# A change to a kernel

A Trainium2 kernel in Tile for eight cores. Each change is traced through the code before it is run; then its result is given, and at the end why.

## The inputs

From the reference program:

~~~python
kernel_name = 'mk_xattn_ffn_d1_seqx_r4_061976'
~~~

The reference program's inputs, by name, type and shape, before any split over the cores:

~~~text
x: bfloat16 [8, 256, 512]
ctx_2048: bfloat16 [8, 256, 512]
L0_xattn_Wq: bfloat16 [512, 512]
L0_xattn_Wk: bfloat16 [128, 512]
L0_xattn_Wv: bfloat16 [128, 512]
L0_xattn_Wfc: bfloat16 [512, 512]
L0_xattn_bfc: bfloat16 [512]
L0_ffn_gate_weight: bfloat16 [8, 512]
L0_ffn_gate_w: bfloat16 [8, 352, 512]
L0_ffn_up_w: bfloat16 [8, 352, 512]
L0_ffn_down_w: bfloat16 [8, 512, 352]
L0_ffn_sh_gate_w: bfloat16 [704, 512]
L0_ffn_sh_up_w: bfloat16 [704, 512]
L0_ffn_sh_down_w: bfloat16 [512, 704]
~~~

## The kernel

This version passes the check below.

~~~python
from contextlib import ExitStack
import concourse.bass as bass
import concourse.tile as tile
from concourse import mybir
from concourse.libnrt import PhysicalAddress, get_dma_mask_from_physical, logical_to_physical_core_id
from concourse.masks import make_identity
from concourse.kernels.custom_comms.operand import DstId, remote_transfer
BF = mybir.dt.bfloat16
F32 = mybir.dt.float32
ALU = mybir.AluOpType
ACT = mybir.ActivationFunctionType
AX = mybir.AxisListType
ENG = mybir.EngineType
GROUPS = [list(range(8))]
ALL = ("core_a", "core_b", "hbm")
P = 128
FC = [(0, 128), (128, 128), (256, 96)]
OVER = 1e34
VMAX = 1e3
SHIFT = 45.0
NK = 32
LIMIT = 128
PIECES = [(0, 1, 4, 0, 2), (1, 4, 8, 0, 1), (2, 4, 8, 1, 2)]
def input_shard_spec():
    return {
        "x": (ALL, None, None),
        "ctx_2048": (ALL, None, None),
        "L0_ffn_gate_w": (ALL, None, None),
        "L0_ffn_up_w": (ALL, None, None),
        "L0_ffn_down_w": (ALL, None, None),
        "L0_ffn_sh_gate_w": (ALL, None),
        "L0_ffn_sh_up_w": (ALL, None),
        "L0_ffn_sh_down_w": (None, ALL),
    }
def _mask(arm, r):
    first = arm.logical - arm.logical % 8
    src, dst = (logical_to_physical_core_id(first + i, arm.node_id_4, trn_type="TRN2") for i in (r, 0))
    return src, dst, get_dma_mask_from_physical(src, dst)
def kernel(tc: tile.TileContext, ins: dict, outs: list) -> None:
    nc = tc.nc
    out = outs[0]
    x, ctx = ins["x"], ins["ctx_2048"]
    V, S, G, T = nc.vector, nc.scalar, nc.gpsimd, nc.tensor
    ORDERED = {ENG.PE, ENG.DVE, ENG.Activation}
    with ExitStack() as es:
        big = es.enter_context(tc.sbuf_pool(name="big", bufs=1))
        work = es.enter_context(tc.sbuf_pool(name="work", bufs=2))
        sEp = es.enter_context(tc.sbuf_pool(name="sE", bufs=8))
        stage = es.enter_context(tc.sbuf_pool(name="stage", bufs=1))
        st0_cm = tc.sbuf_pool(name="st0", bufs=1)
        st0 = st0_cm.__enter__()
        xs = big.tile([P, 2, 512], BF, name="xs")
        cs = st0.tile([P, 2, 512], BF, name="cs")
        wk = st0.tile([P, 512], BF, name="wk")
        wq = st0.tile([P, 4, 512], BF, name="wq")
        rx = big.tile([P, 8192], BF, name="rx")
        every = rx[:].rearrange("p (r t d) -> p r t d", r=8, t=2)
        wfc = rx[:, 0:2048].rearrange("p (a d) -> p a d", a=4)
        gw = rx[:, 2048:3584].rearrange("p (a d) -> p a d", a=3)
        uw = rx[:, 3584:5120].rearrange("p (a d) -> p a d", a=3)
        dw = rx[:, 5120:6528].rearrange("p (a d) -> p a d", a=4)
        sg = stage.tile([88, 512], BF, name="sg")
        su = stage.tile([88, 512], BF, name="su")
        sd = rx[:, 6528:6880].rearrange("p (a d) -> p a d", a=4)
        wv = rx[:, 6880:7392]
        bfcB = rx[:, 7392:7904]
        bfc = stage.tile([1, 512], BF, name="bfc")
        rw = stage.tile([8, 512], BF, name="rw")
        wqr = ins["L0_xattn_Wq"].rearrange("(a p) d -> p a d", p=P)
        nc.sync.dma_start(out=xs[:], in_=x[0].rearrange("(t p) d -> p t d", p=P))
        nc.scalar.dma_start(out=wk[:], in_=ins["L0_xattn_Wk"][:, :])
        nc.scalar.dma_start(out=cs[:], in_=ctx[0].rearrange("(t p) d -> p t d", p=P))
        nc.sync.dma_start(out=wq[:, 0:2], in_=wqr[:, 0:2])
        nc.sync.dma_start(out=wq[:, 2:4], in_=wqr[:, 2:4])
        nc.sync.dma_start(out=wv, in_=ins["L0_xattn_Wv"][:, :])
        nc.sync.dma_start(out=sg[:], in_=ins["L0_ffn_sh_gate_w"][:, :])
        nc.sync.dma_start(out=su[:], in_=ins["L0_ffn_sh_up_w"][:, :])
        nc.sync.dma_start(out=sd, in_=ins["L0_ffn_sh_down_w"].rearrange("(a p) f -> p a f", p=P))
        for wt_, nm in ((gw, "L0_ffn_gate_w"), (uw, "L0_ffn_up_w")):
            nc.sync.dma_start(out=wt_[:, 0:2, :], in_=ins[nm][0, 0:256].rearrange("(a p) d -> p a d", p=P))
        nc.sync.dma_start(out=dw, in_=ins["L0_ffn_down_w"][0].rearrange("(a p) f -> p a f", p=P))
        for wt_, nm in ((gw, "L0_ffn_gate_w"), (uw, "L0_ffn_up_w")):
            nc.sync.dma_start(out=wt_[:96, 2, :], in_=ins[nm][0, 256:352])
        nc.sync.dma_start(out=wfc, in_=ins["L0_xattn_Wfc"].rearrange("(a p) d -> p a d", p=P))
        nc.sync.dma_start(out=rw[:], in_=ins["L0_ffn_gate_weight"][:, :])
        nc.sync.dma_start(out=bfc[:], in_=ins["L0_xattn_bfc"][:].unsqueeze(0))
        nc.sync.dma_start(out=bfcB, in_=ins["L0_xattn_bfc"][:].partition_broadcast(P))
        dummy = st0.tile([P, 512], BF, name="dummy")
        identt = big.tile([P, P], BF, name="ident")
        ident = identt[:]
        Kp = big.tile([P, 8, 256], BF, name="Kp")
        KB = big.tile([P, 8, 4, NK], BF, name="KB")
        Qaug = big.tile([P, 2, 32, 32], BF, name="Qaug")
        selK = st0.tile([P, 8, 4, 32], BF, name="selK")
        shA = stage.tile([P, 1216], BF, name="shA")
        exA = [stage.tile([P, 8 * fn + 512], BF, name=f"exA{j}") for j, (f0, fn) in enumerate(FC)]
        V1 = big.tile([P, 2, 8, 17], BF, name="V1")
        nhalf = big.tile([P, 1], F32, name="nhalf")
        biasK = big.tile([P, 1], F32, name="biasK")
        shift = big.tile([P, 1], F32, name="shift")
        V.memset(dummy[:], 0.0)
        make_identity(nc, ident)
        G.memset(nhalf[:], -0.5)
        G.memset(shift[:], -SHIFT)
        G.memset(selK[:].rearrange("p a b c -> p (a b c)").bitcast(F32), 0.0)
        G.memset(Qaug[:].rearrange("p a b c -> p (a b c)").bitcast(F32), 0.0)
        ln = {}
        def ln_stats(src, t, name):
            st = work.tile([P, 6], F32, name=name + "st")
            mv = work.tile([P, 2], F32, name=name + "mv")
            ve = work.tile([P, 1], F32, name=name + "ve")
            rs = work.tile([P, 1], F32, name=name + "rs")
            ln[name, t] = (mv, rs)
            V.bn_stats(out=st[:], in_=src)
            yield
            V.bn_aggr(out=mv[:], in_=st[:])
            yield
            V.tensor_scalar_add(ve[:], mv[:, 1:2], 1e-5)
            G.tensor_tensor(out=rs[:], in0=ve[:], in1=nhalf[:], op=ALU.pow)
        def evac(o, i, eng, scale=None):
            if eng == "v":
                if scale is None:
                    V.tensor_copy(o, i)
                else:
                    V.tensor_scalar_mul(o, i, scale)
            elif scale is None:
                S.copy(o, i)
            else:
                S.mul(o, i, scale)
        xn = st0.tile([P, 2, 512], BF, name="xn")
        xnT = st0.tile([P, 4, 256], BF, name="xnT")
        cT = stage.tile([P, 4, 256], BF, name="cT")
        wkT = st0.tile([P, 4, P], BF, name="wkT")
        wvT = stage.tile([P, 4, P], BF, name="wvT")
        wqT = st0.tile([P, 4, 512], BF, name="wqT")
        kT = st0.tile([P, 256], BF, name="kT")
        wfcT = big.tile([P, 4, 512], BF, name="wfcT")
        rwT = big.tile([P, 4, 8], BF, name="rwT")
        a_sh = big.tile([P, 8, 1216], BF, name="a_sh")
        a_ex = [big.tile([P, 8, 8 * fn + 512], BF, name=f"a_ex{j}") for j, (f0, fn) in enumerate(FC)]
        QM0 = big.tile([P, 2, 8, 128], BF, name="QM0")
        cc_cm = tc.collective(replica_groups=GROUPS, sems=4,
                              shared_outs=[a_sh[:], a_ex[0][:], a_ex[1][:], a_ex[2][:]])
        cc = cc_cm.__enter__()
        sems = cc.sems
        def bcast(i, dst, src):
            inc = cc.remote_dma_broadcast_einops(dst, src, remote_sem=sems[i], repeat="R p f -> S p R f")
            cc.wait_inc(sems[i], inc, acquire=[dst])
        def tr4(pool, src, dst, n_in=P, n_out=P, eng="v", scale=None, name="ptr"):
            pt = pool.tile([P, 4, 128], BF, name=name)
            for k in range(4):
                T.transpose(pt[:n_out, k, 0:n_in], src(k), identt[:n_in, 0:n_in])
            yield
            evac(dst, pt[:n_out, :, 0:n_in], eng, scale)
        def run(g):
            for _ in g:
                pass
        def rows(w, *idx):
            return lambda k: w[idx + (slice(k * 128, (k + 1) * 128),)]
        def qtr(pool, t, c0, n, dst, name="pf", eng="v"):
            pt = pool.tile([P, 4, 128], BF, name=name)
            for c in range(n):
                T.transpose(pt[:, c, :], Qaug[:, t, 4 * (c0 + c):4 * (c0 + c) + 4, :].rearrange("p h s -> p (h s)"), ident)
            yield
            evac(dst, pt[:, 0:n, :], eng)
        with tc.psum_pool(name="ps0", bufs=3) as ps0, tc.psum_pool(name="psj", bufs=4) as psj, \
                tc.psum_pool(name="psd", bufs=1) as psd, tc.manual_schedule(engines=ORDERED):
            pd = psd.tile([P, 512], F32, name="pd")
            for _ in range(7):
                T.matmul(pd[:], dummy[:, 0:128], dummy[:], start=True, stop=True)
            V.memset(KB[:], 0.0)
            g0, g1 = ln_stats(xs[:, 0, :], 0, "ln1"), ln_stats(xs[:, 1, :], 1, "ln1")
            next(g0), next(g1)
            tk = tr4(ps0, rows(wk, slice(None)), wkT[:])
            next(tk)
            next(g0), next(g1)
            run(g0)
            V.tensor_copy(selK[:, :, :, 0:16], ident.rearrange("p (c d) -> p c d", c=8).unsqueeze(2).to_broadcast([P, 8, 4, 16]))
            run(tk)
            run(g1)
            tc0 = tr4(ps0, rows(cs, slice(None), 0), cT[:, :, 0:128], eng="a")
            tc1 = tr4(ps0, rows(cs, slice(None), 1), cT[:, :, 128:256])
            next(tc0), next(tc1)
            run(tc0), run(tc1)
            V.tensor_reduce(out=biasK[:], in_=ident.rearrange("p (r s) -> p r s", s=32)[:, :, 16],
                            op=ALU.add, axis=AX.X, negate=True)
            V.tensor_scalar(xn[:, 0, :], xs[:, 0, :], ln["ln1", 0][0][:, 0:1], ln["ln1", 0][1][:], ALU.subtract, ALU.mult)
            tq = [tr4(ps0, rows(wq, slice(None), a), wqT[:, :, a * 128:(a + 1) * 128], eng="aava"[a]) for a in range(4)]
            next(tq[0])
            kps = psj.tile([P, 512], F32, name="pj")
            for k in range(4):
                T.matmul(kps[:, 0:256], wkT[:, k, :], cT[:, k, :], start=(k == 0), stop=(k == 3))
            run(tq[0])
            V.tensor_copy(kT[:], kps[:, 0:256])
            next(tq[1])
            V.tensor_scalar(xn[:, 1, :], xs[:, 1, :], ln["ln1", 1][0][:, 0:1], ln["ln1", 1][1][:], ALU.subtract, ALU.mult)
            run(tq[1])
            tx = [tr4(ps0, rows(xn, slice(None), t), xnT[:, :, t * 128:(t + 1) * 128], eng="v") for t in range(2)]
            next(tx[0])
            run(tx[0])
            def kproj(i):
                kp2 = psj.tile([P, 2, 256], F32, name="pj")
                for j in range(2):
                    T.matmul(kp2[:, j, :], selK[:, 2 * i + j, :, :].rearrange("p r s -> p (r s)"), kT[:], start=True, stop=True)
                if i % 2:
                    V.tensor_scalar_add(Kp[:, 2 * i:2 * i + 2, :], kp2[:], biasK[:])
                else:
                    S.activation(Kp[:, 2 * i:2 * i + 2, :], kp2[:], ACT.Identity, bias=biasK[:])
            kproj(0)
            next(tq[2])
            kproj(1)
            next(tq[3])
            run(tq[3])
            run(tq[2])
            kproj(2)
            kproj(3)
            for r in range(4):
                sl = slice(32 * r, 32 * r + 32)
                V.tensor_copy(KB[sl, :, r, :], Kp[sl, :, 0:NK])
            next(tx[1])
            run(tx[1])
            def qproj(t, eng):
                qps = psj.tile([P, 512], F32, name="pj")
                for k in range(4):
                    T.matmul(qps[:], xnT[:, k, t * 128:(t + 1) * 128], wqT[:, k, :], start=(k == 0), stop=(k == 3))
                evac(Qaug[:, t, :, 0:16], qps[:].rearrange("p (h d) -> p h d", d=16), eng)
            qproj(0, "a")
            run(qtr(ps0, 0, 0, 4, QM0[:, 0, 0:4, :], name="ptr"))
            qproj(1, "a")
            run(qtr(ps0, 0, 4, 4, QM0[:, 0, 4:8, :], name="ptr"))
        G.memset(V1[:], 1.0)
        G.memset(shA[:, 704:1216].bitcast(F32), 0.0)
        G.memset(exA[2][:, 768:1280].bitcast(F32), 0.0)
        st0_cm.__exit__(None, None, None)
        mid = es.enter_context(tc.sbuf_pool(name="mid", bufs=1))
        sA = es.enter_context(tc.sbuf_pool(name="sA", bufs=2))
        onesm = mid.tile([P, P], BF, name="onesm")
        ltri = mid.tile([P, P], BF, name="ltri")
        iotai = mid.tile([P, P], mybir.dt.int32, name="iotai")
        iota1 = mid.tile([P, P], BF, name="iota1")
        iota8 = mid.tile([P, 8], F32, name="iota8")
        gsb = mid.tile([P, 2, 8], F32, name="gsb")
        att = mid.tile([P, 2, 512], BF, name="att")
        attT = mid.tile([P, 4, 256], BF, name="attT")
        xsT = mid.tile([P, 4, 256], BF, name="xsT")
        xb = mid.tile([P, 2, 512], F32, name="xb")
        x1 = mid.tile([P, 2, 512], F32, name="x1")
        h = mid.tile([P, 2, 512], BF, name="h")
        hT = mid.tile([P, 4, 256], BF, name="hT")
        oh = mid.tile([P, 2, 8, P], BF, name="oh")
        ohT = mid.tile([P, 8, 2, P], BF, name="ohT")
        wg = mid.tile([P, 2, 4, 8], BF, name="wg")
        wg32 = mid.tile([P, 4, 8], F32, name="wg32")
        bfcT = mid.tile([P, 4], BF, name="bfcT")
        L0 = mid.tile([P, 2, 8], F32, name="L0")
        nsg = mid.tile([P, 8], F32, name="nsg")
        wt = mid.tile([P, 2, 8], BF, name="wt")
        Mb = mid.tile([P, 2, 8], BF, name="Mb")
        ws = mid.tile([P, 8], F32, name="ws")
        cnt = mid.tile([P, 9], mybir.dt.int32, name="cnt")
        vmx = mid.tile([P, 1], F32, name="vmx")
        over = mid.tile([P, 5], BF, name="over")
        smx = mid.tile([P, 5], F32, name="smx")
        fin = mid.tile([P, 2, 512], BF, name="fin")
        def tables():
            G.memset(onesm[:], 1.0)
            G.memset(ltri[:], 1.0)
            G.affine_select(out=ltri[:], in_=ltri[:], compare_op=ALU.is_gt, fill=0.0, base=0, pattern=[[1, P]], channel_multiplier=-1)
            G.iota(iotai[:], [[1, P]], base=0, channel_multiplier=0)
            G.tensor_scalar_add(iota1[:], iotai[:], 1.0)
            G.tensor_copy(iota8[:], iotai[:, 0:8])
            G.memset(gsb[:], -3e38)
            for t in range(2):
                G.tensor_tensor(out=xb[:, t, :], in0=xs[:, t, :], in1=bfcB, op=ALU.add)
            G.memset(rx[:, 7904:8192].bitcast(F32), 0.0)
            for c0 in (3072, 4608):
                G.memset(rx[96:128, c0:c0 + 512].bitcast(F32), 0.0)
        def f_v(pool, t):
            vps = pool.tile([P, 512], F32, name="pf")
            for k in range(4):
                T.matmul(vps[:, 0:128], cT[:, k, t * 128:(t + 1) * 128], wvT[:, k, :], start=(k == 0), stop=(k == 3))
            yield
            evac(V1[:, t, :, 0:16], vps[:, 0:128].rearrange("p (g d) -> p g d", g=8), "v")
        shv = shA[:, 0:704].rearrange("p (k f) -> p k f", k=4)
        def f_sd(pool):
            yield from tr4(pool, lambda k: sd[:, k, :], shA[:88, 704:1216].rearrange("p (k f) -> p k f", k=4),
                           n_out=88, eng="a", scale=0.5, name="pf")
            bcast(0, a_sh[:], shA[:])
            tables()
        fills = [lambda p: tr4(p, rows(wv, slice(None)), wvT[:], eng="a", name="pf"),
                 lambda p: f_v(p, 0), lambda p: f_v(p, 1),
                 lambda p: tr4(p, rows(sg, slice(None)), shv[:, :, 0:88], n_in=88, eng="a", name="pf"),
                 lambda p: tr4(p, rows(su, slice(None)), shv[:, :, 88:176], n_in=88, eng="v", name="pf"), f_sd]
        def f_gate(pool, j, fn, w, off, eng):
            v = exA[j][:, 0:8 * fn].rearrange("p (k w f) -> p k w f", k=4, w=2)
            return tr4(pool, lambda k: w[:fn, j, k * 128:(k + 1) * 128], v[:, :, off, :], n_in=fn, eng=eng, name="pf")
        def f_down(pool, j, f0, fn):
            yield from tr4(pool, lambda k: dw[:, k, f0:f0 + fn],
                           exA[j][:fn, 8 * fn:8 * fn + 512].rearrange("p (k f) -> p k f", k=4), n_out=fn, eng="v", scale=0.5, name="pf")
            bcast(1 + j, a_ex[j][:], exA[j][:])
        for j, (f0, fn) in enumerate(FC):
            fills += [lambda p, j=j, fn=fn: f_gate(p, j, fn, gw, 0, "a"), lambda p, j=j, fn=fn: f_gate(p, j, fn, uw, 1, "v"),
                      lambda p, j=j, f0=f0, fn=fn: f_down(p, j, f0, fn)]
        def f_bfcT(pool):
            pt = pool.tile([P, 512], F32, name="pf")
            for k in range(4):
                T.matmul(pt[:, k:k + 1], bfc[0:1, k * 128:(k + 1) * 128], onesm[0:1, 0:1], start=True, stop=True)
            yield
            evac(bfcT[:], pt[:, 0:4], "v")
        def f_wg(pool):
            pt = pool.tile([P, 512], F32, name="pf")
            ptv = pt[:, 0:32].rearrange("p (i e) -> p i e", i=4)
            for i in range(4):
                for a in range(4):
                    T.matmul(ptv[:, i, :], wfc[:, a, i * 128:(i + 1) * 128], rwT[:, a, :], start=(a == 0), stop=(a == 3))
            yield
            V.tensor_copy(wg32[:], ptv)
            G.tensor_copy(wg[:, 0], wg32[:])
            G.tensor_tensor(out=wg[:, 1], in0=wg32[:], in1=wg[:, 0], op=ALU.subtract)
        def f_L0(pool):
            pt = pool.tile([P, 512], F32, name="pf")
            for k in range(4):
                T.matmul(pt[:, 16:24], onesm[:], rwT[:, k, :], start=(k == 0), stop=(k == 3))
            for t in range(2):
                for k in range(4):
                    T.matmul(pt[:, 8 * t:8 * t + 8], xsT[:, k, t * 128:(t + 1) * 128], rwT[:, k, :], start=(k == 0), stop=False)
                for k in range(4):
                    T.matmul(pt[:, 8 * t:8 * t + 8], bfcT[:, k:k + 1].to_broadcast([P, P]), rwT[:, k, :], start=False, stop=(k == 3))
            yield
            V.tensor_copy(L0[:], pt[:, 0:16].rearrange("p (t e) -> p t e", t=2))
            V.tensor_scalar_mul(nsg[:], pt[:, 16:24], -1.0)
        fills += [lambda p, a=a: tr4(p, rows(wfc, slice(None), a), wfcT[:, :, a * 128:(a + 1) * 128], eng="vavv"[a], name="pf") for a in range(4)]
        fills += [lambda p: tr4(p, rows(rw, slice(None)), rwT[:], n_in=8, eng="v", name="pf"), f_bfcT,
                  lambda p: tr4(p, rows(xs, slice(None), 0), xsT[:, :, 0:128], eng="a", name="pf"),
                  lambda p: tr4(p, rows(xs, slice(None), 1), xsT[:, :, 128:256], eng="v", name="pf"), f_wg, f_L0]
        def chain_a(t, pool, name, eng):
            ta = tr4(pool, rows(att, slice(None), t), attT[:, :, t * 128:(t + 1) * 128], eng=eng, name=name)
            next(ta)
            run(ta)
            yield
            pp = pool.tile([P, 512], F32, name=name)
            for k in range(4):
                T.matmul(pp[:], attT[:, k, t * 128:(t + 1) * 128], wfcT[:, k, :], start=(k == 0), stop=(k == 3))
            lg = pool.tile([P, 512], F32, name=name)
            for k in range(4):
                for p in range(2):
                    T.matmul(lg[:, 0:8], attT[:, k, t * 128:(t + 1) * 128], wg[:, p, k, :],
                             start=(k == 0 and p == 0), stop=(k == 3 and p == 1))
            yield
            V.tensor_tensor(out=x1[:, t, :], in0=pp[:], in1=xb[:, t, :], op=ALU.add)
            z1 = work.tile([P, 8], F32, name="z1")
            V.tensor_tensor(out=z1[:], in0=lg[:, 0:8], in1=L0[:, t, :], op=ALU.add)
            yield
            yield from ln_stats(x1[:, t, :], t, "ln2")
            mv, rs = ln["ln2", t]
            z = work.tile([P, 8], F32, name="z")
            ln["z", t] = z
            V.scalar_tensor_tensor(out=z[:], in0=nsg[:], scalar=mv[:, 0:1], in1=z1[:], op0=ALU.mult, op1=ALU.add)
        def make_h(t, eng):
            mv, rs = ln["ln2", t]
            eng.tensor_scalar(h[:, t, :], x1[:, t, :], mv[:, 0:1], rs[:], ALU.subtract, ALU.mult)
        def chain_b(t):
            mv, rs = ln["ln2", t]
            z = ln["z", t]
            V.tensor_reduce(out=gsb[:, t, 0:4], in_=z[:].rearrange("p (g e) -> p g e", e=2), op=ALU.max, axis=AX.X)
            yield
            g8 = work.tile([P, 8], F32, name="g8")
            V.max(out=g8[:], in_=gsb[:, t, :])
            yield
            pen = work.tile([P, 4], F32, name="pen")
            V.tensor_scalar(pen[:], gsb[:, t, 0:4], g8[:, 1:2], -1e30, ALU.is_lt, ALU.mult)
            le = work.tile([P, 8], F32, name="le")
            V.tensor_scalar(le[:], z[:], g8[:, 0:1], rs[:], ALU.subtract, ALU.mult)
            ex = work.tile([P, 8], F32, name="ex")
            sm = work.tile([P, 1], F32, name="sm")
            S.activation(ex[:], le[:], ACT.Exp, accum_out=sm[:])
            yield
            me = work.tile([P, 8], F32, name="me")
            V.tensor_tensor(out=me[:].rearrange("p (g e) -> p g e", e=2), in0=z[:].rearrange("p (g e) -> p g e", e=2),
                            in1=pen[:].unsqueeze(2).to_broadcast([P, 4, 2]), op=ALU.add)
            yield
            M = work.tile([P, 8], F32, name="Ma")
            for i in range(2):
                m8 = work.tile([P, 8], F32, name=f"m8{i}")
                V.max(out=m8[:], in_=me[:])
                yield
                ix = work.tile([P, 8], mybir.dt.uint32, name=f"ix{i}")
                V.max_index(out=ix[:], in_max=m8[:], in_values=me[:])
                yield
                ixf = work.tile([P, 1], F32, name=f"ixf{i}")
                V.tensor_copy(ixf[:], ix[:, 0:1])
                yield
                if i == 0:
                    V.tensor_scalar(M[:], iota8[:], ixf[:], None, ALU.is_equal)
                    rsm = work.tile([P, 1], F32, name="rsm")
                    V.reciprocal(rsm[:], sm[:])
                    yield
                    me2 = work.tile([P, 8], F32, name="me2")
                    V.scalar_tensor_tensor(out=me2[:], in0=M[:], scalar=-2e30, in1=me[:], op0=ALU.mult, op1=ALU.add)
                    me = me2
                    yield
                else:
                    V.scalar_tensor_tensor(out=Mb[:, t, :], in0=iota8[:], scalar=ixf[:], in1=M[:], op0=ALU.is_equal, op1=ALU.add)
                    yield
            V.scalar_tensor_tensor(out=wt[:, t, :], in0=ex[:], scalar=rsm[:], in1=Mb[:, t, :], op0=ALU.mult, op1=ALU.mult)
        def rank(t, pool, name):
            rk = pool.tile([P, 512], F32, name=name)
            if t == 1:
                T.matmul(rk[:, 0:8], onesm[:], Mb[:, 0, :], start=True, stop=False)
            T.matmul(rk[:, 0:8], ltri[:], Mb[:, t, :], start=(t == 0), stop=True)
            if t == 1:
                for u in range(2):
                    T.matmul(rk[:, 8:16], onesm[:], Mb[:, u, :], start=(u == 0), stop=(u == 1))
                T.matmul(rk[:, 16:21], onesm[:], over[:], start=True, stop=True)
            yield
            rp = work.tile([P, 8], BF, name="rp")
            V.scalar_tensor_tensor(out=rp[:], in0=rk[:, 0:8], scalar=1.0, in1=Mb[:, t, :], op0=ALU.add, op1=ALU.mult)
            if t == 1:
                V.tensor_scalar(cnt[:, 0:8], rk[:, 8:16], 1.0, 128.0, ALU.max, ALU.min)
                V.tensor_reduce(out=cnt[:, 8:9], in_=rk[:, 8:21], op=ALU.max, axis=AX.X)
            yield rp
        def onehot(t, rp, e0, e1, eng):
            eng.tensor_tensor(out=oh[:, t, e0:e1], in0=iota1[:].unsqueeze(1).to_broadcast([P, e1 - e0, P]),
                              in1=rp[:, e0:e1].unsqueeze(2).to_broadcast([P, e1 - e0, P]), op=ALU.is_equal)
        def ohT4(t, half, pool, name, eng):
            pt = pool.tile([P, 4, 128], BF, name=name)
            for e in range(4):
                T.transpose(pt[:, e, :], oh[:, t, 4 * half + e, :], ident)
            yield
            evac(ohT[:, 4 * half:4 * half + 4, t, :], pt[:], eng)
        with tc.psum_pool(name="psS", bufs=1) as psS, tc.psum_pool(name="psT", bufs=1) as psT,                 tc.psum_pool(name="psO", bufs=1) as psO, tc.psum_pool(name="psF", bufs=2) as psF,                 tc.manual_schedule(engines=ORDERED):
            Es, ovs, QM1 = {}, {}, {}
            def stA(i):
                t, c = divmod(2 * i, 8)
                sp = psS.tile([P, 2, 4, NK], F32, name="sp")
                for j in range(2):
                    T.matmul(sp[:, j], QM0[:, t, c + j, :], KB[:, c + j], start=True, stop=True)
                V.reduce_max(out=Qaug[:, t, 4 * c:4 * c + 8, 16], in_=sp[:].rearrange("p j r k -> p (j r) k"), axis=AX.X)
            def stB(i):
                t, c = divmod(2 * i, 8)
                QM1[i] = work.tile([P, 2, 128], BF, name="QM1", bufs=3)
                return qtr(psF, t, c, 2, QM1[i][:])
            def stC(i, half):
                t, c = divmod(2 * i, 8)
                sts = [psT.tile([P, 2, 2, 128], F32, name=f"st{2 * half + rr}") for rr in range(2)]
                for j in range(2):
                    for kt in range(2):
                        for rr in range(2):
                            sl = slice(32 * (2 * half + rr), 32 * (2 * half + rr) + 32)
                            T.matmul(sts[rr][:, j, kt, :], Kp[sl, c + j, kt * 128:(kt + 1) * 128], QM1[i][sl, j, :],
                                     start=True, stop=True)
                for rr in range(2):
                    E = sEp.tile([P, 2, 2, 128], BF, name="E")
                    S.activation(E[:], sts[rr][:], ACT.Exp, scale=0.25, bias=shift[:])
                    Es[i, half, rr] = E
            def stD(i, half):
                t, c = divmod(2 * i, 8)
                if c % 4 == 0 and half == 0:
                    ovs[i // 2] = psO.tile([P, 16, 17], F32, name="ov")
                ov = ovs[i // 2]
                for rr in range(2):
                    E = Es.pop((i, half, rr))
                    for j in range(2):
                        for kt in range(2):
                            T.matmul(ov[:, 4 * ((c + j) % 4) + 2 * half + rr, :], E[:, j, kt, :], V1[:, kt, c + j, :],
                                     start=(kt == 0), stop=(kt == 1))
                if c % 4 == 2 and half == 1:
                    rc = work.tile([P, 16], F32, name="rc")
                    V.reciprocal(rc[:], ov[:, :, 16])
                    V.tensor_reduce(out=smx[:, i // 2:i // 2 + 1], in_=ov[:, :, 16], op=ALU.max, axis=AX.X)
                    V.tensor_tensor(out=att[:, t, (c // 4) * 256:(c // 4) * 256 + 256].rearrange("p (h d) -> p h d", d=16),
                                    in0=ov[:, :, 0:16], in1=rc[:].unsqueeze(2).to_broadcast([P, 16, 16]), op=ALU.mult)
            def tile0():
                ca = chain_a(0, psF, "pf", "a")
                next(ca)
                yield
                next(ca)
                next(ca)
                yield
                yield from ca
                yield
                make_h(0, G)
                yield from chain_b(0)
                yield
                r = rank(0, psF, "pf")
                next(r)
                yield
                rp = next(r)
                onehot(0, rp, 0, 8, V)
                yield
                th = tr4(psF, rows(h, slice(None), 0), hT[:, :, 0:128], eng="a", name="pf")
                next(th)
                yield
                run(th)
                yield
                for half in range(2):
                    to = ohT4(0, half, psF, "pf", "va"[half])
                    next(to)
                    yield
                    run(to)
            c0 = tile0()
            plan = {0: 5, 1: 5, 2: 5, 3: 6, 4: 6}
            extra = {1: [lambda p: qtr(p, 1, 0, 4, QM0[:, 1, 0:4, :])], 2: [lambda p: qtr(p, 1, 4, 4, QM0[:, 1, 4:8, :], eng="a")]}
            for i in range(8 + 2):
                todo = list(extra.get(i, []))
                todo += [fills.pop(0) for _ in range(plan.get(i, 0)) if fills]
                def slot(n=3, i=i, todo=todo):
                    if todo:
                        run(todo.pop(0)(psF))
                    elif i >= 6:
                        for _ in range(n):
                            next(c0, None)
                if i < 8:
                    stA(i)
                slot()
                if 0 <= i - 1 < 8:
                    stC(i - 1, 0)
                if 0 <= i - 2 < 8:
                    stD(i - 2, 1)
                slot()
                slot()
                if i < 8:
                    b = stB(i)
                    next(b)
                if 0 <= i - 1 < 8:
                    stC(i - 1, 1)
                if i < 8:
                    run(b)
                slot()
                if 0 <= i - 1 < 8:
                    stD(i - 1, 0)
                slot()
                while todo:
                    slot()
            assert not fills
            run(c0)
        cc_cm.__exit__(None, None, None)
        def silu_mul(b, n, fn):
            gv, uv = (x_[:fn, 0:n * P] for x_ in b)
            th = sA.tile([P, 512], F32, name="th")
            S.activation(th[:fn, 0:n * P], gv, ACT.Tanh, scale=0.5)
            yield
            sl = sA.tile([P, 512], F32, name="sl")
            V.scalar_tensor_tensor(out=sl[:fn, 0:n * P], in0=th[:fn, 0:n * P], scalar=1.0, in1=gv, op0=ALU.add, op1=ALU.mult)
            a = sA.tile([P, 512], BF, name="a", bufs=3)
            V.tensor_tensor(out=a[:fn, 0:n * P], in0=uv, in1=sl[:fn, 0:n * P], op=ALU.mult)
            yield a
        cc = es.enter_context(tc.collective(replica_groups=GROUPS, sems=3, shared_outs=[every]))
        with tc.psum_pool(name="psA", bufs=1) as psA, tc.psum_pool(name="psY", bufs=2) as psY, \
                tc.psum_pool(name="psG", bufs=1) as psG, tc.manual_schedule(engines=ORDERED):
            acc = [psA.tile([P, 512], F32, name=f"acc{t}") for t in range(2)]
            gu = [[psG.tile([P, 512], F32, name=f"gu{b}{w}") for w in range(2)] for b in range(2)]
            started = [False, False]
            turn = [0]
            def banks():
                turn[0] += 1
                return gu[turn[0] % 2]
            def shared_gu(t, g):
                b = banks()
                for r in range(4):
                    for w in range(2):
                        for k in range(4):
                            c0 = k * 176 + w * 88
                            T.matmul(b[w][:88, r * 128:(r + 1) * 128], a_sh[:, 4 * g + r, c0:c0 + 88], hT[:, k, t * 128:(t + 1) * 128],
                                     start=(k == 0), stop=(k == 3))
                return silu_mul(b, 4, 88)
            def to_acc(t, lhsT, rhs, last=False):
                T.matmul(acc[t][:], lhsT, rhs, start=not started[t], stop=last)
                started[t] = True
            def shared_down(t, g, a):
                for r in range(4):
                    to_acc(t, a[:88, r * 128:(r + 1) * 128], a_sh[:88, 4 * g + r, 704:1216])
            def wslot():
                pw = psY.tile([P, 512], F32, name="py")
                for e in range(8):
                    for t in range(2):
                        T.matmul(pw[:, e:e + 1], oh[:, t, e, :], wt[:, t, e:e + 1], start=(t == 0), stop=(t == 1))
                yield
                V.tensor_copy(ws[:], pw[:, 0:8])
            def gather(e):
                hg = psY.tile([P, 4, 128], F32, name="py")
                for k in range(4):
                    for t in range(2):
                        T.matmul(hg[:, k, :], h[:, t, k * 128:(k + 1) * 128], oh[:, t, e, :], start=(t == 0), stop=(t == 1))
                yield
                hs = sA.tile([P, 4, 128], BF, name="hs", bufs=3)
                evac(hs[:], hg[:], "a")
                yield hs
            def expert_gu(e, hs, sr):
                b = banks()
                for j, (f0, fn) in enumerate(FC):
                    for w in range(2):
                        for k in range(4):
                            c0 = k * 2 * fn + w * fn
                            T.matmul(b[w][:, j * 128:(j + 1) * 128].shape_from_register(sr[e]), a_ex[j][:, e, c0:c0 + P],
                                     hs[:, k, :].shape_from_register(sr[e]), start=(k == 0), stop=(k == 3))
                return silu_mul(b, 3, P)
            def expert_down(e, a):
                y = psY.tile([P, 512], F32, name="py")
                for j, (f0, fn) in enumerate(FC):
                    T.matmul(y[:], a[:fn, j * 128:(j + 1) * 128], a_ex[j][:fn, e, 8 * fn:8 * fn + 512], start=(j == 0), stop=(j == 2))
                yield
                ys = sA.tile([P, 512], BF, name="ys")
                S.activation(ys[:], y[:], ACT.Copy, scale=ws[:, e:e + 1])
                yield ys
            def scatter(e, ys):
                for t in range(2):
                    to_acc(t, ohT[:, e, t, :], ys[:], last=(e == 7))
            c1 = chain_a(1, psY, "py", "v")
            next(c1)
            next(c1)
            for b in gu:
                for w in range(2):
                    T.matmul(b[w][:], Kp[:, 0, 0:128], Qaug[:, 0, 0:16, :].rearrange("p h s -> p (h s)"), start=True, stop=True)
            s00 = shared_gu(0, 0)
            next(c1)
            next(s00)
            run(c1)
            b1 = chain_b(1)
            next(b1), next(b1)
            s01 = shared_gu(0, 1)
            a00 = next(s00)
            make_h(1, V)
            V.tensor_reduce(out=vmx[:], in_=V1[:].rearrange("p a b c -> p (a b c)"), op=ALU.max, axis=AX.X, apply_absolute_value=True)
            V.tensor_scalar_mul(smx[:, 4:5], vmx[:], OVER / VMAX)
            V.tensor_scalar(over[:], smx[:], OVER, 256.0, ALU.is_gt, ALU.mult)
            next(b1)
            next(s01)
            th = tr4(psY, rows(h, slice(None), 1), hT[:, :, 128:256], eng="a", name="py")
            next(th)
            run(th)
            shared_down(0, 0, a00)
            for _ in range(4):
                next(b1)
            a01 = next(s01)
            run(b1)
            s10 = shared_gu(1, 0)
            next(s10)
            rk = rank(1, psY, "py")
            next(rk)
            rp = next(rk)
            onehot(1, rp, 0, 4, V)
            onehot(1, rp, 4, 8, V)
            shared_down(0, 1, a01)
            a10 = next(s10)
            _, regs = nc.values_load_multi_w_load_instructions(cnt[0:1, 0:8], engines=[ENG.PE], min_val=1, max_val=128,
                                                               skip_runtime_bounds_check_because="clamped to 1..128 when written")
            flag = nc.values_load(cnt[0:1, 8:9], min_val=0, max_val=1 << 20,
                                  skip_runtime_bounds_check_because="a sum of counts")
            sr = [T.shape_register(e) for e in range(8)]
            for i in range(2):
                T.move_shape(sr[4 * i:4 * i + 4], [[(1, v)] for v in regs[4 * i:4 * i + 4]])
            hss, aas, yss = {}, {}, {}
            ga = gather(0)
            next(ga)
            s11 = shared_gu(1, 1)
            hss[0] = next(ga)
            next(s11)
            shared_down(1, 0, a10)
            ga = gather(1)
            next(ga)
            hss[1] = next(ga)
            a11 = next(s11)
            ex0 = expert_gu(0, hss[0], sr)
            next(ex0)
            w_ = wslot()
            next(w_)
            run(w_)
            aas[0] = next(ex0)
            for half in range(2):
                to = ohT4(1, half, psY, "py", "va"[half])
                next(to)
                run(to)
            shared_down(1, 1, a11)
            for e in range(1, 10):
                if e < 8:
                    ex = expert_gu(e, hss[e], sr)
                    next(ex)
                if e + 1 < 8:
                    ga = gather(e + 1)
                    next(ga)
                    hss[e + 1] = next(ga)
                if 0 <= e - 1 < 8:
                    dn = expert_down(e - 1, aas[e - 1])
                    next(dn)
                    yss[e - 1] = next(dn)
                if e < 8:
                    aas[e] = next(ex)
                if 0 <= e - 2 < 8:
                    scatter(e - 2, yss[e - 2])
            for t in range(2):
                V.tensor_tensor(out=fin[:, t, :], in0=acc[t][:], in1=x1[:, t, :], op=ALU.add)
        def general():
            with tc.psum_pool(name="gS", bufs=1) as gS, tc.psum_pool(name="gT", bufs=2) as gT,                     tc.psum_pool(name="gO", bufs=1) as gO, tc.psum_pool(name="gF", bufs=1) as gF:
                for i in range(16):
                    t, c = divmod(i, 8)
                    for r in range(4):
                        sl = slice(32 * r, 32 * r + 32)
                        sp = gS.tile([P, 512], F32, name=f"gs{r}")
                        T.matmul(sp[:, 0:256], QM0[sl, t, c, :], Kp[sl, c, :], start=True, stop=True)
                        V.reduce_max(out=Qaug[:, t, 4 * c + r:4 * c + r + 1, 16], in_=sp[:, 0:256], axis=AX.X)
                    qm = work.tile([P, 2, 128], BF, name="QM1", bufs=3)
                    run(qtr(gF, t, c, 1, qm[:, 0:1, :]))
                    if c % 4 == 0:
                        ov = gO.tile([P, 16, 17], F32, name="gov")
                    for r in range(4):
                        sl = slice(32 * r, 32 * r + 32)
                        st = gT.tile([P, 2, 128], F32, name="gst")
                        for kt in range(2):
                            T.matmul(st[:, kt, :], Kp[sl, c, kt * 128:(kt + 1) * 128], qm[sl, 0, :], start=True, stop=True)
                        E = sEp.tile([P, 2, 2, 128], BF, name="E")
                        S.activation(E[:, 0], st[:], ACT.Exp, scale=0.25)
                        for kt in range(2):
                            T.matmul(ov[:, 4 * (c % 4) + r, :], E[:, 0, kt, :], V1[:, kt, c, :], start=(kt == 0), stop=(kt == 1))
                    if c % 4 == 3:
                        rc = work.tile([P, 16], F32, name="rc")
                        V.reciprocal(rc[:], ov[:, :, 16])
                        V.tensor_tensor(out=att[:, t, (c // 4) * 256:(c // 4) * 256 + 256].rearrange("p (h d) -> p h d", d=16),
                                        in0=ov[:, :, 0:16], in1=rc[:].unsqueeze(2).to_broadcast([P, 16, 16]), op=ALU.mult)
            with tc.psum_pool(name="gA", bufs=1) as gA, tc.psum_pool(name="gY", bufs=4) as gY:
                acc = [gA.tile([P, 512], F32, name=f"gacc{t}") for t in range(2)]
                b = [gA.tile([P, 512], F32, name=f"ggu{w}") for w in range(2)]
                rps = []
                for t in range(2):
                    run(chain_a(t, gY, "gy", "v"))
                    make_h(t, V)
                    run(chain_b(t))
                    r = rank(t, gY, "gy")
                    next(r)
                    rpk = mid.tile([P, 8], BF, name=f"rpk{t}")
                    V.tensor_copy(rpk[:], next(r)[:])
                    rps.append(rpk)
                    run(tr4(gY, rows(h, slice(None), t), hT[:, :, t * 128:(t + 1) * 128], name="gy"))
                for t in range(2):
                    for g in range(2):
                        for r in range(4):
                            for w in range(2):
                                for k in range(4):
                                    c0 = k * 176 + w * 88
                                    T.matmul(b[w][:88, r * 128:(r + 1) * 128], a_sh[:, 4 * g + r, c0:c0 + 88],
                                             hT[:, k, t * 128:(t + 1) * 128], start=(k == 0), stop=(k == 3))
                        *_, a = silu_mul(b, 4, 88)
                        for r in range(4):
                            T.matmul(acc[t][:], a[:88, r * 128:(r + 1) * 128], a_sh[:88, 4 * g + r, 704:1216],
                                     start=(g == 0 and r == 0), stop=False)
                for lo in range(2):
                    for t in range(2):
                        if lo:
                            V.tensor_scalar_add(rps[t][:], rps[t][:], -128.0)
                        onehot(t, rps[t], 0, 8, V)
                        for half in range(2):
                            run(ohT4(t, half, gY, "gy", "v"))
                    for e in range(8):
                        pw = gY.tile([P, 512], F32, name="gy")
                        for t in range(2):
                            T.matmul(pw[:, 0:1], oh[:, t, e, :], wt[:, t, e:e + 1], start=(t == 0), stop=(t == 1))
                        V.tensor_copy(ws[:, e:e + 1], pw[:, 0:1])
                        hg = gY.tile([P, 4, 128], F32, name="gy")
                        for k in range(4):
                            for t in range(2):
                                T.matmul(hg[:, k, :], h[:, t, k * 128:(k + 1) * 128], oh[:, t, e, :], start=(t == 0), stop=(t == 1))
                        hs = sA.tile([P, 4, 128], BF, name="hs", bufs=3)
                        V.tensor_copy(hs[:], hg[:])
                        for j, (f0, fn) in enumerate(FC):
                            for w in range(2):
                                for k in range(4):
                                    c0 = k * 2 * fn + w * fn
                                    T.matmul(b[w][:, j * 128:(j + 1) * 128], a_ex[j][:, e, c0:c0 + P], hs[:, k, :], start=(k == 0), stop=(k == 3))
                        *_, a = silu_mul(b, 3, P)
                        y = gY.tile([P, 512], F32, name="gy")
                        for j, (f0, fn) in enumerate(FC):
                            T.matmul(y[:], a[:fn, j * 128:(j + 1) * 128], a_ex[j][:fn, e, 8 * fn:8 * fn + 512], start=(j == 0), stop=(j == 2))
                        ys = sA.tile([P, 512], BF, name="ys")
                        S.activation(ys[:], y[:], ACT.Copy, scale=ws[:, e:e + 1])
                        for t in range(2):
                            T.matmul(acc[t][:], ohT[:, e, t, :], ys[:], start=False, stop=(lo == 1 and e == 7))
                for t in range(2):
                    V.tensor_tensor(out=fin[:, t, :], in0=acc[t][:], in1=x1[:, t, :], op=ALU.add)
        with tc.If(flag > LIMIT):
            general()
        for arm in tc.SwitchCoreId([ENG.Pool]):
            rank = arm.logical % 8
            if rank:
                src_core, dst_core, mask = _mask(arm, rank)
                pa = PhysicalAddress.from_phys(dst_core)
                for i, r0, r1, t0, t1 in PIECES:
                    if r0 <= rank < r1:
                        cc.remote_dma_fused([remote_transfer(
                            dst_ids=[DstId(rid=pa.rid, pnc=pa.pnc)], dma_engine_mask=mask, remote_sem=cc.sems[i].sem,
                            src=fin[:, t0:t1, :], dst=every[:, rank, t0:t1, :])])
            else:
                cc.wait_entry_barrier(synchronizes=[every])
                for i, r0, r1, t0, t1 in PIECES:
                    n_inc = sum(bin(_mask(arm, r)[2]).count("1") for r in range(r0, r1))
                    cc.wait_inc(cc.sems[i], n_inc, acquire=[every[:, r0:r1, t0:t1, :]])
        nc.sync.dma_start(out=out[0].rearrange("(t p) d -> p t d", p=P), in_=fin[:])
        q = 0
        for i, r0, r1, t0, t1 in PIECES:
            for r in range(r0, r1):
                (nc.scalar, nc.sync)[q % 2].dma_start(out=out[r].rearrange("(t p) d -> p t d", p=P)[:, t0:t1], in_=every[:, r, t0:t1, :])
                q += 1
~~~

## The check

Each version is built for the chip and then run in the instruction-level simulator with its race detector on. The run must end, and the outputs must be finite and agree with the reference within bounds. A version can fail by a data race, a semaphore race, a deadlock, NaN or inf, wrong values, a read of memory that it has not written, or a refusal by the build. The simulator fills memory that was never written with NaN and refuses most reads of bytes that still belong to an earlier tile. Tile gives a tile its slot at its first write; tiles of one tag take their slots in the order in which the code first writes them, while other ready work may be reordered; a deadlock over slots is found when the kernel is built.

## Change 1, to the kernel above

~~~diff
--- before.py
+++ after.py
@@ -123,6 +123,8 @@
                     V.tensor_copy(o, i)
                 else:
                     V.tensor_scalar_mul(o, i, scale)
+            elif eng == "g":
+                G.tensor_copy(o, i)
             elif scale is None:
                 S.copy(o, i)
             else:
@@ -282,32 +284,33 @@
             yield
             evac(V1[:, t, :, 0:16], vps[:, 0:128].rearrange("p (g d) -> p g d", g=8), "v")
         shv = shA[:, 0:704].rearrange("p (k f) -> p k f", k=4)
-        def f_sd(pool):
+        SC = {"v": "v", "a": "a", "g": "v"}
+        def f_sd(pool, g):
             yield from tr4(pool, lambda k: sd[:, k, :], shA[:88, 704:1216].rearrange("p (k f) -> p k f", k=4),
-                           n_out=88, eng="a", scale=0.5, name="pf")
+                           n_out=88, eng=SC[g], scale=0.5, name="pf")
             bcast(0, a_sh[:], shA[:])
             tables()
-        fills = [lambda p: tr4(p, rows(wv, slice(None)), wvT[:], eng="a", name="pf"),
-                 lambda p: f_v(p, 0), lambda p: f_v(p, 1),
-                 lambda p: tr4(p, rows(sg, slice(None)), shv[:, :, 0:88], n_in=88, eng="a", name="pf"),
-                 lambda p: tr4(p, rows(su, slice(None)), shv[:, :, 88:176], n_in=88, eng="v", name="pf"), f_sd]
-        def f_gate(pool, j, fn, w, off, eng):
+        fills = [lambda p, g: tr4(p, rows(wv, slice(None)), wvT[:], eng=g, name="pf"),
+                 lambda p, g: f_v(p, 0), lambda p, g: f_v(p, 1),
+                 lambda p, g: tr4(p, rows(sg, slice(None)), shv[:, :, 0:88], n_in=88, eng=g, name="pf"),
+                 lambda p, g: tr4(p, rows(su, slice(None)), shv[:, :, 88:176], n_in=88, eng=g, name="pf"), f_sd]
+        def f_gate(pool, j, fn, w, off, g):
             v = exA[j][:, 0:8 * fn].rearrange("p (k w f) -> p k w f", k=4, w=2)
-            return tr4(pool, lambda k: w[:fn, j, k * 128:(k + 1) * 128], v[:, :, off, :], n_in=fn, eng=eng, name="pf")
-        def f_down(pool, j, f0, fn):
+            return tr4(pool, lambda k: w[:fn, j, k * 128:(k + 1) * 128], v[:, :, off, :], n_in=fn, eng=g, name="pf")
+        def f_down(pool, j, f0, fn, g):
             yield from tr4(pool, lambda k: dw[:, k, f0:f0 + fn],
-                           exA[j][:fn, 8 * fn:8 * fn + 512].rearrange("p (k f) -> p k f", k=4), n_out=fn, eng="v", scale=0.5, name="pf")
+                           exA[j][:fn, 8 * fn:8 * fn + 512].rearrange("p (k f) -> p k f", k=4), n_out=fn, eng=SC[g], scale=0.5, name="pf")
             bcast(1 + j, a_ex[j][:], exA[j][:])
         for j, (f0, fn) in enumerate(FC):
-            fills += [lambda p, j=j, fn=fn: f_gate(p, j, fn, gw, 0, "a"), lambda p, j=j, fn=fn: f_gate(p, j, fn, uw, 1, "v"),
-                      lambda p, j=j, f0=f0, fn=fn: f_down(p, j, f0, fn)]
-        def f_bfcT(pool):
+            fills += [lambda p, g, j=j, fn=fn: f_gate(p, j, fn, gw, 0, g), lambda p, g, j=j, fn=fn: f_gate(p, j, fn, uw, 1, g),
+                      lambda p, g, j=j, f0=f0, fn=fn: f_down(p, j, f0, fn, g)]
+        def f_bfcT(pool, g):
             pt = pool.tile([P, 512], F32, name="pf")
             for k in range(4):
                 T.matmul(pt[:, k:k + 1], bfc[0:1, k * 128:(k + 1) * 128], onesm[0:1, 0:1], start=True, stop=True)
             yield
             evac(bfcT[:], pt[:, 0:4], "v")
-        def f_wg(pool):
+        def f_wg(pool, g):
             pt = pool.tile([P, 512], F32, name="pf")
             ptv = pt[:, 0:32].rearrange("p (i e) -> p i e", i=4)
             for i in range(4):
@@ -317,7 +320,7 @@
             V.tensor_copy(wg32[:], ptv)
             G.tensor_copy(wg[:, 0], wg32[:])
             G.tensor_tensor(out=wg[:, 1], in0=wg32[:], in1=wg[:, 0], op=ALU.subtract)
-        def f_L0(pool):
+        def f_L0(pool, g):
             pt = pool.tile([P, 512], F32, name="pf")
             for k in range(4):
                 T.matmul(pt[:, 16:24], onesm[:], rwT[:, k, :], start=(k == 0), stop=(k == 3))
@@ -329,10 +332,10 @@
             yield
             V.tensor_copy(L0[:], pt[:, 0:16].rearrange("p (t e) -> p t e", t=2))
             V.tensor_scalar_mul(nsg[:], pt[:, 16:24], -1.0)
-        fills += [lambda p, a=a: tr4(p, rows(wfc, slice(None), a), wfcT[:, :, a * 128:(a + 1) * 128], eng="vavv"[a], name="pf") for a in range(4)]
-        fills += [lambda p: tr4(p, rows(rw, slice(None)), rwT[:], n_in=8, eng="v", name="pf"), f_bfcT,
-                  lambda p: tr4(p, rows(xs, slice(None), 0), xsT[:, :, 0:128], eng="a", name="pf"),
-                  lambda p: tr4(p, rows(xs, slice(None), 1), xsT[:, :, 128:256], eng="v", name="pf"), f_wg, f_L0]
+        fills += [lambda p, g, a=a: tr4(p, rows(wfc, slice(None), a), wfcT[:, :, a * 128:(a + 1) * 128], eng=g, name="pf") for a in range(4)]
+        fills += [lambda p, g: tr4(p, rows(rw, slice(None)), rwT[:], n_in=8, eng=g, name="pf"), f_bfcT,
+                  lambda p, g: tr4(p, rows(xs, slice(None), 0), xsT[:, :, 0:128], eng=g, name="pf"),
+                  lambda p, g: tr4(p, rows(xs, slice(None), 1), xsT[:, :, 128:256], eng=g, name="pf"), f_wg, f_L0]
         def chain_a(t, pool, name, eng):
             ta = tr4(pool, rows(att, slice(None), t), attT[:, :, t * 128:(t + 1) * 128], eng=eng, name=name)
             next(ta)
@@ -428,11 +431,11 @@
                 T.transpose(pt[:, e, :], oh[:, t, 4 * half + e, :], ident)
             yield
             evac(ohT[:, 4 * half:4 * half + 4, t, :], pt[:], eng)
-        with tc.psum_pool(name="psS", bufs=1) as psS, tc.psum_pool(name="psT", bufs=1) as psT,                 tc.psum_pool(name="psO", bufs=1) as psO, tc.psum_pool(name="psF", bufs=2) as psF,                 tc.manual_schedule(engines=ORDERED):
+        with tc.psum_pool(name="psT", bufs=1) as psT,                 tc.psum_pool(name="psO", bufs=1) as psO, tc.psum_pool(name="psF", bufs=3) as psF,                 tc.manual_schedule(engines=ORDERED):
             Es, ovs, QM1 = {}, {}, {}
             def stA(i):
                 t, c = divmod(2 * i, 8)
-                sp = psS.tile([P, 2, 4, NK], F32, name="sp")
+                sp = psF.tile([P, 2, 4, NK], F32, name="pf")
                 for j in range(2):
                     T.matmul(sp[:, j], QM0[:, t, c + j, :], KB[:, c + j], start=True, stop=True)
                 V.reduce_max(out=Qaug[:, t, 4 * c:4 * c + 8, 16], in_=sp[:].rearrange("p j r k -> p (j r) k"), axis=AX.X)
@@ -499,39 +502,38 @@
                     yield
                     run(to)
             c0 = tile0()
-            plan = {0: 5, 1: 5, 2: 5, 3: 6, 4: 6}
-            extra = {1: [lambda p: qtr(p, 1, 0, 4, QM0[:, 1, 0:4, :])], 2: [lambda p: qtr(p, 1, 4, 4, QM0[:, 1, 4:8, :], eng="a")]}
-            for i in range(8 + 2):
-                todo = list(extra.get(i, []))
-                todo += [fills.pop(0) for _ in range(plan.get(i, 0)) if fills]
-                def slot(n=3, i=i, todo=todo):
-                    if todo:
-                        run(todo.pop(0)(psF))
-                    elif i >= 6:
-                        for _ in range(n):
-                            next(c0, None)
-                if i < 8:
-                    stA(i)
-                slot()
+            fills.insert(3, lambda p, g: qtr(p, 1, 0, 4, QM0[:, 1, 0:4, :], eng=g))
+            fills.insert(9, lambda p, g: qtr(p, 1, 4, 4, QM0[:, 1, 4:8, :], eng=g))
+            def fill(engs):
+                for g in engs:
+                    if fills:
+                        run(fills.pop(0)(psF, g))
+            def chain(n):
+                for _ in range(n):
+                    next(c0, None)
+            stA(0)
+            run(stB(0))
+            for i in range(10):
                 if 0 <= i - 1 < 8:
-                    stC(i - 1, 0)
+                    stC(i - 1, 1)
                 if 0 <= i - 2 < 8:
                     stD(i - 2, 1)
-                slot()
-                slot()
-                if i < 8:
-                    b = stB(i)
-                    next(b)
-                if 0 <= i - 1 < 8:
-                    stC(i - 1, 1)
-                if i < 8:
-                    run(b)
-                slot()
+                if i + 1 < 8:
+                    stA(i + 1)
+                fill("vav")
+                if i >= 6:
+                    chain(4)
                 if 0 <= i - 1 < 8:
                     stD(i - 1, 0)
-                slot()
-                while todo:
-                    slot()
+                if i < 8:
+                    stC(i, 0)
+                if i + 1 < 8:
+                    b = stB(i + 1)
+                    next(b)
+                    run(b)
+                fill("vv")
+                if i >= 6:
+                    chain(5)
             assert not fills
             run(c0)
         cc_cm.__exit__(None, None, None)
~~~

### Trace

1. Hunks in the diff's order.
- `evac` gains `elif eng == "g": G.tensor_copy(o, i)`.
- `f_sd`, `f_gate`, `f_down`, `f_bfcT`, `f_wg`, `f_L0` and every lambda in `fills` take a second argument `g`. It names the evacuating engine, with `SC` mapping "g" to "v" for scaled copies.
- Pool `psS` is gone, `psF` has `bufs=3`, and `sp` becomes a tile of tag "pf".
- `plan`/`extra`/`slot` are replaced. Two `qtr` fills enter at list indices 3 and 9, and `stA(0)` and `stB(0)` run ahead of the loop. The loop body is reordered, using `fill` and `chain`.

2. Does the new `evac` arm put GpSimd on PSUM? Every `evac` source is a PSUM tile, and the PSUM page of the Trainium skill says GpSimd cannot touch PSUM. The letters that reach it come from `fill("vav")` and `fill("vv")`, the older literals "a"/"v", and strings such as `"va"[half]`. None is "g", so the arm is never emitted.

3. Are the calls well formed? `run(fills.pop(0)(psF, g))` passes two positionals. `lambda p, g, j=j, fn=fn` and `lambda p, g, a=a` keep their defaults bound. `f_down(p, j, f0, fn, g)` matches `def f_down(pool, j, f0, fn, g)`. Bare `f_sd`, `f_bfcT`, `f_wg` and `f_L0` accept `(pool, g)`. `c0` in `chain` is the kernel-level `c0 = tile0()`; the other `c0` names are locals of nested functions.

4. Banks. `st0`..`st3` are 2*2*128*4 = 2048 bytes each, so 4 banks. `ov` is 16*17*4 = 1088 bytes, 1 bank. "pf" has 3 slots of at most 2048 bytes, 3 banks. The total is 8 of 8, as 1+4+1+2 was before.

5. Count of fills: 6 + 9 + 4 + 6 = 25, plus 2 inserted = 27. Each trip takes 3 + 2 = 5, so trips 0 to 4 take 25 and trip 5 takes the last two, `f_wg` and `f_L0`. `assert not fills` holds.

6. Order of the fills by index:
- 0 wv, 1 and 2 `f_v`, 3 `qtr` (QM0 t=1, 0:4), 4 sg, 5 su, 6 `f_sd`;
- 7 gate0, 8 up0, 9 `qtr` (4:8), 10 down0, 11 to 13 for j=1, 14 to 16 for j=2;
- 17 to 20 wfc, 21 rw, 22 bfcT, 23 and 24 xs, 25 wg, 26 L0.

`f_v` needs `wvT`, index 0. `f_bfcT` needs `onesm`, written by `tables()` at 6. `f_wg` needs `rwT` at 21. `f_L0` needs `xsT` and `bfcT`. All writers precede their readers in the code.

7. Is `QM0[:, 1]` ready, and taken before column 16 of `Qaug` is filled? The two `qtr` fills run in trips 0 and 1. `stA(4)` is the first with t=1; it runs in trip 3, reads `QM0[:, 1, 0:2]` and only then writes `Qaug[:, 1, 0:8, 16]`. So the copies still see the zero from `G.memset(Qaug...)`. `QM0[:, 0]` was written in the first phase for `stA(0)`.

8. Loop by hand.
- Before the loop: `stA(0)`, `stB(0)` set `QM1[0]`.
- Trip 0: `stA(1)`, three fills, `stC(0,0)`, `stB(1)`, two fills.
- Trip 1: `stC(0,1)`, `stA(2)`, fills, `stD(0,0)`, `stC(1,0)`, `stB(2)`.
- Trip 2: `stC(1,1)`, `stD(0,1)`, `stA(3)`, fills, `stD(1,0)`, `stC(2,0)`, `stB(3)`.
- Trip 8: `stC(7,1)`, `stD(6,1)`, `stD(7,0)`. Trip 9: `stD(7,1)`.

Every `Es.pop` follows its `stC`. `V1` is complete in trip 0, ahead of `stD(0,0)`.

9. Does `ov` survive being rebuilt with one buffer? A new one is made in `stD(i,0)` for even i, in trip i+1. The old one is finished by `stD(i-1,1)`, at the head of that same trip. For i=2 that is trip 3: `stD(1,1)` with its reciprocal, max and multiply, then `stD(2,0)`. The old reads precede the new write.

10. Slots of the other tags. `QM1` has 3: `stB(3)` in trip 2 reuses the slot of `QM1[0]`, last read by `stC(0,1)` in trip 1. `E` has 8: four `stC` calls, (0,0), (0,1), (1,0), (1,1), fill it. The ninth write is in `stC(2,0)`, trip 2, after `stD(0,0)` popped the first two. `st2` and `st3` are rewritten one trip later, after their Exp.

11. Could "pf" deadlock with `sp` in it? `sp` is consumed at once by `reduce_max`, and each fill and `stB` is drained by `run`. `chain_a` holds `pp` and `lg` together, but `tile0` does `next(ca)`, `next(ca)` with no yield between. `rank`, the `h` transpose and `ohT4` hold one tile across a yield. The last `stA(7)` and `stB(7)` come in trip 6, so at most one held tile meets a new one, with three slots. Every releasing read precedes, in code, the write that needs its slot; the ordered engines cannot form a cycle.

12. PSUM hazards. In `stC` row group r always writes `st{r}`, one bank per row tile, which satisfies the row-tile warning of the Trainium skill's PSUM page. `sp` receives two `start=True` matmuls in one bank at disjoint columns; that page says the flag clears bits and not data, and neither accumulates further. "pf" banks change hands only after the earlier tile's reader, through Tile's slot dependency.

13. `chain` begins in trip 6. `att[:, 0]` is completed by `stD(3,1)` in trip 5; `wfcT`, `wg`, `L0` and `xb` have writers coded earlier. `smx[:, 3]` comes from `stD(7,1)` in trip 9, before `over`. `run(c0)` would drain any rest.

14. Changed engines. `f_sd` at index 6 gets "a" and uses `S.mul` as before. down0 (10) gets "v", down1 (13) "v", down2 (16) "a": scaling by 0.5 into SBUF on either engine. These are bf16 PSUM reads, which both engines may do. Each `bcast` still follows all writers of its source in code, in the same sequence on every core, with the same semaphore indices 0 to 3.

15. Weighing. No fault was found. The riskiest new access is `sp` sharing tag "pf" with fills and the chain; `V.reduce_max` directly after its matmuls, with three slots, closes it. Next is `QM0[:, 1]`, closed by the inserts at 3 and 9. The forecast is a pass; the leftover doubt lies in the scheduling of the unordered Pool work.

Verdict before the run: it passes the check (chance of passing: 90 in 100).

### Result

The version passed the check.

## Why change 1 passed

A near version was refused by the build:

~~~text
ValueError: I-434 (InstTensorCopy): ins[0], tensor 'pf_429', is in PSUM, which the Pool engine (nc.gpsimd) cannot read or write, and the compiler refuses it. Issue this instruction on nc.vector or nc.scalar, or give it a tensor in SBUF
~~~

From that version to this one:

~~~diff
--- before.py
+++ after.py
@@ -297,5 +297,5 @@
         def f_gate(pool, j, fn, w, off, g):
             v = exA[j][:, 0:8 * fn].rearrange("p (k w f) -> p k w f", k=4, w=2)
-            return tr4(pool, lambda k: w[:fn, j, k * 128:(k + 1) * 128], v[:, :, off, :], n_in=fn, eng=eng, name="pf")
+            return tr4(pool, lambda k: w[:fn, j, k * 128:(k + 1) * 128], v[:, :, off, :], n_in=fn, eng=g, name="pf")
         def f_down(pool, j, f0, fn, g):
             yield from tr4(pool, lambda k: dw[:, k, f0:f0 + fn],
@@ -521,5 +521,5 @@
                 if i + 1 < 8:
                     stA(i + 1)
-                fill("vga")
+                fill("vav")
                 if i >= 6:
                     chain(4)
@@ -532,5 +532,5 @@
                     next(b)
                     run(b)
-                fill("vgv")
+                fill("vv")
                 if i >= 6:
                     chain(5)
~~~

The change most easily breaks at the new arm `elif eng == "g": G.tensor_copy(o, i)`. Every `evac` source is a PSUM tile, and GpSimd may not touch PSUM: the PSUM skill page states the rule and the message repeats it.

The version holds because no caller passes "g". Its fill strings are `fill("vav")` and `fill("vv")`, and the other letters are "a" or "v", so the arm is never emitted.

The near version had `fill("vga")` and `fill("vgv")`. In trip 0 the first "g" meets index 1, `f_v`, which ignores it and evacuates with "v". The second meets index 4, the `sg` transpose, whose `tr4` passes `eng=g` to `evac` without a scale. That is the refused InstTensorCopy reading `pf_429`: the message names a "pf" tile and no source line, but this is the only copy that "g" sends to GpSimd before index 7. At index 7 the near version's `f_gate` says `eng=eng`, a name that no enclosing scope defines, so tracing could not have gone past it. The first hunk mends that second fault, which the message does not report.

Dropping "g" also cuts a trip from six fills to five, which still empties the 27 by trip 5. The other new risk, `sp` in tag "pf", is held by `V.reduce_max` directly after its matmuls and by three slots. The eight-bank total is unchanged.

The trace in hindsight. Step 2 decided the case: it took every letter that reaches `evac` and found no "g", which is exactly where the near version was refused. The recounts agree: 8 banks; 27 fills, 25 of them in trips 0 to 4; `QM0[:, 1]` filled in trips 0 and 1 and first read by `stA(4)` in trip 3; `ov` finished by `stD(1,1)` before `stD(2,0)` in trip 3; the ninth `E` in `stC(2,0)`. Step 15's doubt about unordered Pool work is settled for the simulated build only; a chip run is not run.

To carry over. When an evacuation helper gains a GpSimd arm and the engine letter comes from a schedule string, match each letter to the fill it lands on: any PSUM source that reaches the GpSimd arm is refused, while an arm that no string selects is harmless.
